# Layer norm feeding sliding-window attention and a ternary linear layer

A Trainium2 kernel in raw Bass for eight cores, and a series of changes to it. Each change is traced through the code, then its result is given.

Each of eight cores handles 4096 tokens in 34 windows of 122 queries against 128 keys, grouped at most four to a block. Rows of 128 tokens are normalised on the vector engine into the two `xn` buffers and transposed into the three `xnt` regions, first through PSUM on the tensor engine and later by transposing DMAs. Per block, `q_job` and `k_job` fill `qt` and `kt`; per window, `v_job`, `scores`, the softmax steps and `att_v` produce attention output, and `f_proj` and `o_proj` accumulate both branches of an output tile in PSUM. The projection jobs rotate through the three banks of `p_p`. The `Queues` object records one instruction list per engine, and `need` places a semaphore wait on the point that an earlier key recorded.

## The reference

~~~python
import numpy as np
import jax
import jax.numpy as jnp
def _softmax(x, axis=-1):
    return jax.nn.softmax(x, axis=axis)
def _gelu(x):
    return jax.nn.gelu(x, approximate=True)
def _silu(x):
    return jax.nn.silu(x)
def _sigmoid(x):
    return jax.nn.sigmoid(x)
def _layernorm(x, axis=-1, eps=1e-5):
    m = jnp.mean(x, axis=axis, keepdims=True)
    v = jnp.var(x, axis=axis, keepdims=True)
    return (x - m) / jnp.sqrt(v + eps)
def _scatter_add(tgt, idx, src, axis=0):
    return tgt.at[idx].add(src)
def _segment_sum(src, seg, n):
    return jax.ops.segment_sum(src, seg, n)
kernel_name = 'mk_prb_d1_jaxref_1024_a4d800'
def setup_inputs(seed: int = 0):
    np.random.seed(seed)
    _w = jnp.asarray
    def _L0_attn_setup():
        import jax, jax.numpy as jnp
        import numpy as np
        B, S, H = (2, 8192, 1024)
        NUM_HEADS = 16
        HEAD_DIM = H // NUM_HEADS
        KERNEL = 7
        DILATION = 1
        SCALE = 1.0 / np.sqrt(HEAD_DIM)
        key = jax.random.key(seed)
        ks = jax.random.split(key, 9)
        init = 0.02
        return {'hidden_states': jax.random.normal(ks[0], (B, S, H), dtype=jnp.float32), 'w_q': jax.random.normal(ks[1], (H, H), dtype=jnp.float32) * init, 'b_q': jnp.zeros((H,), dtype=jnp.float32), 'w_k': jax.random.normal(ks[2], (H, H), dtype=jnp.float32) * init, 'b_k': jnp.zeros((H,), dtype=jnp.float32), 'w_v': jax.random.normal(ks[3], (H, H), dtype=jnp.float32) * init, 'b_v': jnp.zeros((H,), dtype=jnp.float32), 'w_o': jax.random.normal(ks[4], (H, H), dtype=jnp.float32) * init, 'b_o': jnp.zeros((H,), dtype=jnp.float32)}
    _L0_attn_in = _L0_attn_setup()
    def _L0_ffn_setup():
        import jax, jax.numpy as jnp
        import numpy as np
        EPS = 1e-05
        @jax.custom_vjp
        def ste_quantize(w):
            scale = jnp.maximum(jnp.mean(jnp.abs(w)), EPS)
            return jnp.clip(jnp.round(w / scale), -1.0, 1.0)
        def _ste_fwd(w):
            return (ste_quantize(w), None)
        def _ste_bwd(_, g):
            return (g,)
        ste_quantize.defvjp(_ste_fwd, _ste_bwd)
        key = jax.random.key(seed)
        k1, k2 = jax.random.split(key)
        x = jax.random.normal(k1, (8, 8192, 1024), dtype=jnp.float32)
        weight = jax.random.normal(k2, (1024, 1024), dtype=jnp.float32) * 0.02
        return {'x': x, 'weight': weight}
    _L0_ffn_in = _L0_ffn_setup()
    _d = {
        "L0_attn_hidden_states": _L0_attn_in["hidden_states"],
        "L0_attn_w_q": _L0_attn_in["w_q"],
        "L0_attn_b_q": _L0_attn_in["b_q"],
        "L0_attn_w_k": _L0_attn_in["w_k"],
        "L0_attn_b_k": _L0_attn_in["b_k"],
        "L0_attn_w_v": _L0_attn_in["w_v"],
        "L0_attn_b_v": _L0_attn_in["b_v"],
        "L0_attn_w_o": _L0_attn_in["w_o"],
        "L0_attn_b_o": _L0_attn_in["b_o"],
        "L0_ffn_weight": _L0_ffn_in["weight"],
    }
    _x0 = _d["L0_attn_hidden_states"]
    _d["L0_attn_hidden_states"] = jax.random.normal(jax.random.fold_in(jax.random.key(seed), 1), (2, 16384, 1024), dtype=_x0.dtype)
    del _x0
    return _d
def reference(L0_attn_hidden_states, L0_attn_w_q, L0_attn_b_q, L0_attn_w_k, L0_attn_b_k, L0_attn_w_v, L0_attn_b_v, L0_attn_w_o, L0_attn_b_o, L0_ffn_weight):
    def _L0_attn_ref(hidden_states, w_q, b_q, w_k, b_k, w_v, b_v, w_o, b_o):
        import jax, jax.numpy as jnp
        import numpy as np
        B, S, H = (2, 8192, 1024)
        NUM_HEADS = 16
        HEAD_DIM = H // NUM_HEADS
        KERNEL = 7
        DILATION = 1
        SCALE = 1.0 / np.sqrt(HEAD_DIM)
        b, s, h = hidden_states.shape
        q = hidden_states @ w_q + b_q
        k = hidden_states @ w_k + b_k
        v = hidden_states @ w_v + b_v
        q = q.reshape(b, s, NUM_HEADS, HEAD_DIM).transpose(0, 2, 1, 3)
        k = k.reshape(b, s, NUM_HEADS, HEAD_DIM).transpose(0, 2, 1, 3)
        v = v.reshape(b, s, NUM_HEADS, HEAD_DIM).transpose(0, 2, 1, 3)
        offsets = (jnp.arange(KERNEL) - KERNEL // 2) * DILATION
        idx = jnp.arange(s)[:, None] + offsets[None, :]
        valid = (idx >= 0) & (idx < s)
        idx_c = jnp.clip(idx, 0, s - 1)
        k_win = k[:, :, idx_c, :]
        v_win = v[:, :, idx_c, :]
        scores = jnp.einsum('bhsd,bhskd->bhsk', q, k_win) * SCALE
        scores = jnp.where(valid[None, None], scores, -jnp.inf)
        attn = jax.nn.softmax(scores, axis=-1)
        out = jnp.einsum('bhsk,bhskd->bhsd', attn, v_win)
        out = out.transpose(0, 2, 1, 3).reshape(b, s, h)
        return out @ w_o + b_o
    def _L0_ffn_ref(x, weight):
        import jax, jax.numpy as jnp
        import numpy as np
        EPS = 1e-05
        @jax.custom_vjp
        def ste_quantize(w):
            scale = jnp.maximum(jnp.mean(jnp.abs(w)), EPS)
            return jnp.clip(jnp.round(w / scale), -1.0, 1.0)
        def _ste_fwd(w):
            return (ste_quantize(w), None)
        def _ste_bwd(_, g):
            return (g,)
        ste_quantize.defvjp(_ste_fwd, _ste_bwd)
        w_ternary = ste_quantize(weight)
        scale = jnp.maximum(jnp.mean(jnp.abs(weight)), EPS)
        return jnp.einsum('bsi,oi->bso', x, w_ternary * scale)
    x = L0_attn_hidden_states
    xn = _layernorm(x, axis=-1)
    x = x + _L0_attn_ref(xn, L0_attn_w_q, L0_attn_b_q, L0_attn_w_k, L0_attn_b_k, L0_attn_w_v, L0_attn_b_v, L0_attn_w_o, L0_attn_b_o) + _L0_ffn_ref(xn, L0_ffn_weight)
    return x
~~~

## The kernel

This version passes the check below.

~~~python
import contextlib
import ml_dtypes
import numpy as np
import concourse.bass as bass
import concourse.mybir as mybir
from concourse.bass_utils import run_bass_kernel_spmd
F32 = mybir.dt.float32
BF16 = mybir.dt.bfloat16
AF = mybir.ActivationFunctionType
ALU = mybir.AluOpType
AX = mybir.AxisListType
H = 1024
NH = 16
NC = 8
OWN = 4096
TQ = 122
KW = 128
NW = 34
BW = 4
NB = (NW + BW - 1) // BW
BQ = BW * TQ
BK = BQ + KW - TQ
NL = 33
NO = OWN // KW
RT = 5
RC = RT * KW
AR = 2 * KW
ROWS = NL * KW
NEG = -1.0e30
def nwin(b):
    return min(BW, NW - BW * b)
def own_rows(i):
    return min(TQ, OWN - TQ * i)
def queries(b):
    return min(BQ, OWN - BQ * b)
def first_tile(b):
    return BQ * b // KW
def last_tile(b):
    return (TQ * (BW * b + nwin(b)) + KW - TQ - 1) // KW
def out_block(t):
    return min(b for b in range(NB) if first_tile(b) <= t and t + 1 <= last_tile(b))
def out_step(t):
    return (KW * t + KW - 1) // TQ
class Queues:
    def __init__(self):
        self.items = {e: [] for e in ("sync", "gpsimd", "tensor", "vector", "scalar")}
        self.count = {}
        self.point = {}
        self.seen = {e: {} for e in self.items}
    def do(self, eng, f, key=None):
        sem = None
        if key is not None:
            sem = eng
            self.count[sem] = self.count.get(sem, 0) + 1
            self.point[key] = (sem, self.count[sem])
        self.items[eng].append((f, sem, 1))
    def dma(self, eng, slot, f, key):
        self.count[slot] = self.count.get(slot, 0) + 16
        self.point[key] = (slot, self.count[slot])
        self.items[eng].append((f, slot, 16))
    def need(self, eng, *keys):
        for key in keys:
            sem, value = self.point[key]
            if self.seen[eng].get(sem, 0) < value:
                self.seen[eng][sem] = value
                self.items[eng].append((None, sem, value))
def build_program():
    nc = bass.Bass("TRN2", target_bir_lowering=False)
    x_h = nc.dram_tensor("x", [ROWS, H], F32, kind="ExternalInput").ap()
    w_h = {n: nc.dram_tensor(n, [H, H], F32, kind="ExternalInput").ap()
           for n in ("wq", "wk", "wv", "wo", "wft")}
    bias_h = nc.dram_tensor("bias", [128, 24], F32, kind="ExternalInput").ap()
    bo_h = nc.dram_tensor("bo", [128, H], F32, kind="ExternalInput").ap()
    id_h = nc.dram_tensor("idm", [128, 128], BF16, kind="ExternalInput").ap()
    mk_h = nc.dram_tensor("mk", [128, 3 * KW], F32, kind="ExternalInput").ap()
    out_h = nc.dram_tensor("out", [OWN, H], F32, kind="ExternalOutput").ap()
    q = Queues()
    NX, NR, NP = 3, 4, 3
    tile_of = {out_step(t): t for t in range(NO)}
    slots = (["cm", "cb", "ci", "bo"] + [f"{n}{k}{j}" for n in ("wq", "wk", "wv", "wo") for k in range(2) for j in range(2)] + [f"x{k}" for k in range(5)] + [f"r{k}" for k in range(NR)]
             + [f"o{k}" for k in range(NR)] + [f"t{k}{j}" for k in range(3) for j in range(RT)] + [f"te{k}" for k in range(2)]
             + [f"f{k}" for k in range(8)])
    with contextlib.ExitStack() as st:
        def sb(name, cols, dt):
            return st.enter_context(nc.sbuf_tensor(name, [128, cols], dt))
        def ps(name, cols=1024, dt=F32):
            return st.enter_context(nc.psum_tensor(name, [128, cols], dt))
        w_b = {n: sb(n + "_b", 8 * H, BF16) for n in ("wq", "wk", "wv", "wo", "wft")}
        xnt = [sb(f"xnt{k}", 8 * RC, BF16) for k in range(3)]
        qt = [sb(f"qt{k}", 8 * BQ + 8, BF16) for k in range(2)]
        kt = [sb(f"kt{k}", 8 * BK, BF16) for k in range(2)]
        v_sb = [sb(f"v{k}", H, BF16) for k in range(2)]
        x_sb = [sb(f"x{k}", H, F32) for k in range(NX)]
        xn = [sb(f"xn{k}", H, BF16) for k in range(2)]
        sm = [sb(f"sm{k}", 8 * KW, F32) for k in range(2)]
        en = [sb(f"en{k}", 8 * KW, BF16) for k in range(2)]
        et2 = sb("et", 2 * H, BF16)
        et = [et2[:, H * k:H * k + H] for k in range(2)]
        idm = sb("idm_sb", 128, BF16)
        att = sb("att", 8 * AR, BF16)
        xr = [sb(f"xr{k}", H, F32) for k in range(NR)]
        brow = sb("brow", H, F32)
        mk = sb("mk_sb", 3 * KW, F32)
        bias = sb("bias_sb", 24, F32)
        bq8 = sb("bq8", 8, F32)
        bvb = sb("bvb", 8 * 128, BF16)
        ones = sb("ones", 128, F32)
        cst = sb("cst", 4, F32)
        bst = [sb(f"bst{k}", 12, F32) for k in range(2)]
        mv = [sb(f"mv{k}", 4, F32) for k in range(2)]
        nmx = [sb(f"nmx{k}", 8, F32) for k in range(2)]
        den = [sb(f"den{k}", 8, F32) for k in range(2)]
        rec = [sb(f"rec{k}", 8, F32) for k in range(2)]
        wab = sb("wab", 16, F32)
        p_p, p_s, p_f = ps("p_p", 512 * NP), ps("p_s"), ps("p_f")
        p_a = ps("p_a", 512)
        p_t = [p_a[:, :].bitcast(BF16), p_f[:, 0:512].bitcast(BF16)]
        wf32 = ([xr[k][:, :] for k in range(NR)]
                + [xnt[2][:, 2 * H * k:2 * H * k + 2 * H].bitcast(F32) for k in range(2)]
                + [et2[:, :].bitcast(F32), att[:, :].bitcast(F32)])
        sems = {n: st.enter_context(nc.semaphore("s_" + n))
                for n in ["sync", "gpsimd", "tensor", "vector", "scalar"] + slots}
        block = st.enter_context(nc.Block())
        def rows_of(b, c, row, n):
            lo = c * RC + row - KW * first_tile(b)
            return xnt[b % 3][:, lo:lo + n]
        def weight_load(n, half, parts=(0, 1)):
            cols = slice(512 * half, 512 * half + 512)
            for k in parts:
                q.dma("gpsimd", f"{n}{half}{k}", lambda e, k=k: e.dma_start(
                    w_b[n][:, 4 * k * H:(4 * k + 4) * H].rearrange("p (c n) -> p c n", c=4, n=H)[:, :, cols],
                    w_h[n][512 * k:512 * k + 512, cols].rearrange("(c p) n -> p c n", c=4, p=128)),
                    ("w", n, half, k))
        def weight(n, half):
            return [("w", n, half, k) for k in range(2)]
        def constant_load():
            q.dma("sync", "cb", lambda e: e.dma_start(bias[:, :], bias_h[:, :]), "bias")
            q.dma("sync", "cm", lambda e: e.dma_start(mk[:, :], mk_h[:, :]), "mk")
        def consts():
            q.do("vector", lambda e: e.memset(ones[:, :], 1.0))
            q.do("vector", lambda e: e.memset(cst[:, 0:1], 1e-5))
            for k in range(2):
                q.do("vector", lambda e, k=k: e.memset(en[k][:, :], 0.0), "en0")
            for k in range(2):
                q.do("vector", lambda e, k=k: e.memset(qt[k][:, 8 * BQ:8 * BQ + 8], 0.0), "qt0")
            q.do("vector", lambda e: e.memset(cst[:, 1:2], -0.5), "cst")
        def bias_forms():
            q.need("vector", "bias")
            q.do("vector", lambda e: e.tensor_scalar_mul(bq8[:, :], bias[:, 0:8], 0.125), "bq8")
            q.do("vector", lambda e: e.tensor_copy(
                bvb[:, :].rearrange("p (c n) -> p c n", c=8, n=128),
                bias[:, 16:24][:, :, None].broadcast_to([128, 8, 128])), "bvb")
        def x_at(r):
            return {3: sm[0], 4: sm[1]}.get(r, x_sb[r % NX])
        def x_load(r):
            if r >= 5:
                q.need("sync", ("xn", {6: 0, 7: 1}.get(r, r - NX)))
            q.dma("sync", f"x{r % 5}", lambda e: e.dma_start(
                x_at(r)[:, :], x_h[KW * r:KW * r + KW, :]), ("x", r))
        def stats(r):
            xs, bs, m = x_at(r), bst[r % 2], mv[r % 2]
            q.need("vector", ("x", r), "cst")
            for k in range(2):
                q.do("vector", lambda e, k=k: e.bn_stats(
                    bs[:, 6 * k:6 * k + 6], xs[:, 512 * k:512 * k + 512]), ("bst", r, k))
            q.need("vector", ("bst", r, 1))
            if r >= 2:
                q.need("vector", ("xn", r - 2))
            q.do("vector", lambda e: e.bn_aggr(m[:, 0:2], bs[:, 0:12]), ("mv", r))
        def rstd(r):
            m = mv[r % 2]
            q.need("scalar", ("mv", r))
            q.do("scalar", lambda e: e.activation(
                m[:, 2:3], m[:, 1:2], AF.Ln, bias=cst[:, 0:1]), ("ln", r))
            q.need("scalar", ("ln", r))
            q.do("scalar", lambda e: e.activation(
                m[:, 3:4], m[:, 2:3], AF.Exp, scale=cst[:, 1:2]), ("rstd", r))
        def normalise(r):
            xs, m, xo = x_at(r), mv[r % 2], xn[r % 2]
            q.need("vector", ("rstd", r))
            if r >= 2:
                q.need("vector", *xn_read[r - 2])
            q.do("vector", lambda e: e.tensor_scalar(
                xo[:, :], xs[:, :], m[:, 0:1], m[:, 3:4], ALU.subtract, ALU.mult), ("xn", r))
        xn_read = {r: [] for r in range(NL)}
        def region_free(eng, b):
            if b == 2:
                q.need(eng, ("ternk", 4), ("ternk", 5))
            if b >= 3:
                t = max(t for t in range(NO) if out_block(t) == b - 3)
                q.need(eng, ("f", t), ("v", BW * (b - 3) + BW - 1), ("qk", b - 3))
        def region_at(b, r):
            lo = KW * (r - first_tile(b))
            return xnt[b % 3][:, :].rearrange("p (c n) -> p c n", c=8, n=RC)[:, :, lo:lo + KW]
        def xn_by_dma(b, r):
            q.need("sync", ("xn", r))
            region_free("sync", b)
            q.dma("sync", f"t{b % 3}{r - first_tile(b)}", lambda e: e.dma_start_transpose(region_at(b, r), xn[r % 2][:, :]),
                  ("xnt", b, r))
            xn_read[r].append(("xnt", b, r))
        t_last = {}
        def xn_by_pe(r, *blocks):
            q.need("tensor", ("xn", r), "idm")
            if r >= 2:
                q.need("tensor", t_last[r - 2])
            for c in range(8):
                q.do("tensor", lambda e, c=c: e.transpose(
                    p_t[r % 2][:, KW * c:KW * c + KW], xn[r % 2][:, 128 * c:128 * c + 128], idm[:, :]),
                    ("txn", r) if c == 7 else None)
            xn_read[r].append(("txn", r))
            for b in blocks:
                q.need("scalar", ("txn", r))
                q.do("scalar", lambda e, b=b: e.copy(
                    region_at(b, r), p_t[r % 2].rearrange("p (c n) -> p c n", c=8, n=KW)), ("xnt", b, r))
                t_last[r] = ("xnt", b, r)
        jobs = [0]
        def next_bank():
            n = jobs[0]
            jobs[0] += 1
            if n >= NP:
                q.need("tensor", ("pev", n - NP))
            return n, p_p[:, 512 * (n % NP):512 * (n % NP) + 512]
        def tiles_of(b):
            return range(first_tile(b), last_tile(b) + 1)
        def q_job(b, c):
            n, bank = next_bank()
            m = queries(b)
            q.need("tensor", *weight("wq", c // 4), *[("xnt", b, r) for r in tiles_of(b)])
            for k in range(8):
                q.do("tensor", lambda e, k=k: e.matmul(
                    bank[:, 0:m],
                    w_b["wq"][:, k * H + 128 * c:k * H + 128 * c + 128],
                    rows_of(b, k, BQ * b + 3, m),
                    start=(k == 0), stop=(k == 7)), ("pj", n) if k == 7 else None)
            q.need("scalar", ("pj", n), "bq8")
            if b >= 2:
                q.need("scalar", ("s", BW * (b - 2) + BW - 1, 1))
            q.do("scalar", lambda e: e.activation(
                qt[b % 2][:, c * BQ:c * BQ + m], bank[:, 0:m], AF.Identity,
                bias=bq8[:, c:c + 1], scale=0.125), ("pev", n))
            q.point[("q", b, c)] = q.point[("pev", n)]
        def k_job(b, c, by="vector"):
            n, bank = next_bank()
            m = queries(b) + KW - TQ
            q.need("tensor", *weight("wk", c // 4), *[("xnt", b, r) for r in tiles_of(b)])
            for k in range(8):
                q.do("tensor", lambda e, k=k: e.matmul(
                    bank[:, 0:m],
                    w_b["wk"][:, k * H + 128 * c:k * H + 128 * c + 128],
                    rows_of(b, k, BQ * b, m),
                    start=(k == 0), stop=(k == 7)), ("pj", n) if k == 7 else None)
            q.point[("qk", b)] = q.point[("pj", n)]
            q.need(by, ("pj", n), "bias")
            if b >= 2:
                q.need(by, ("s", BW * (b - 2) + BW - 1, 1))
            to = kt[b % 2][:, c * BK:c * BK + m]
            if by == "vector":
                q.do("vector", lambda e: e.tensor_scalar(
                    to, bank[:, 0:m], bias[:, 8 + c:9 + c], None, ALU.add), ("pev", n))
            else:
                q.do("scalar", lambda e: e.activation(
                    to, bank[:, 0:m], AF.Identity, bias=bias[:, 8 + c:9 + c]), ("pev", n))
            q.point[("k", b, c)] = q.point[("pev", n)]
        v_open = {}
        def v_job(i, jh):
            b, w = divmod(i, BW)
            n, bank = next_bank()
            q.need("tensor", *weight("wv", jh), *[("xnt", b, r) for r in tiles_of(b)])
            for k in range(8):
                q.do("tensor", lambda e, k=k: e.matmul(
                    bank, rows_of(b, k, TQ * i, KW),
                    w_b["wv"][:, k * H + 512 * jh:k * H + 512 * jh + 512],
                    start=(k == 0), stop=(k == 7)), ("pj", n) if k == 7 else None)
            if jh == 1:
                q.point[("v", i)] = q.point[("pj", n)]
            v_open[(i, jh)] = (n, bank)
        def v_evict(i, jh):
            n, bank = v_open.pop((i, jh))
            q.need("scalar", ("pj", n))
            if i >= 2:
                q.need("scalar", ("av", i - 2, 1))
            q.do("scalar", lambda e: e.copy(v_sb[i % 2][:, 512 * jh:512 * jh + 512], bank), ("pev", n))
            q.point[("vsb", i, jh)] = q.point[("pev", n)]
        def scores(i, hf):
            b, w = divmod(i, BW)
            q.need("tensor", "qt0")
            for c in range(4 * hf, 4 * hf + 4):
                q.need("tensor", ("q", b, min(c + 1, 7)), ("k", b, c))
            if i >= 1 or hf:
                q.need("tensor", ("sadd", i, 0) if hf else ("sadd", i - 1, 1))
            for c in range(4 * hf, 4 * hf + 4):
                for par in range(2):
                    col = 512 * par + KW * (c % 4)
                    rows = slice(64 * par, 64 * par + 64)
                    q.do("tensor", lambda e, c=c, col=col, rows=rows: e.matmul(
                        p_s[:, col:col + KW],
                        qt[b % 2][rows, c * BQ + w * TQ:c * BQ + w * TQ + KW],
                        kt[b % 2][rows, c * BK + w * TQ:c * BK + w * TQ + KW],
                        start=True, stop=True),
                        ("s", i, hf) if (c % 4 == 3 and par == 1) else None)
        def heads(t, n=TQ):
            return t[0:n, :].rearrange("p (h n) -> p h n", h=8, n=KW)
        def mask_max(i, hf):
            mt = 0 if i == 0 else (2 if i == NW - 1 else 1)
            q.need("vector", ("s", i, hf), "mk")
            if i >= 1:
                q.need("vector", ("en", i - 1, hf))
            q.do("vector", lambda e: e.tensor_tensor(
                heads(sm[hf]), heads(p_s),
                mk[0:TQ, KW * mt:KW * mt + KW][:, None, :].broadcast_to([TQ, 8, KW]),
                ALU.add), ("sadd", i, hf))
            q.need("vector", ("sadd", i, hf))
            if i >= 1:
                q.need("vector", ("exp", i - 1, hf))
            q.do("vector", lambda e: e.tensor_reduce(
                nmx[hf][0:TQ, :], heads(sm[hf]), AX.X, ALU.max, negate=True), ("nmx", i, hf))
        def exps(i, hf, of=range(8)):
            q.need("scalar", ("nmx", i, hf))
            if i >= 1:
                q.need("scalar", ("rec", i - 1, hf))
            for h in of:
                q.do("scalar", lambda e, h=h: e.activation(
                    sm[hf][0:TQ, KW * h:KW * h + KW], sm[hf][0:TQ, KW * h:KW * h + KW], AF.Exp,
                    bias=nmx[hf][0:TQ, h:h + 1], accum_out=den[hf][0:TQ, h:h + 1]),
                    ("exp", i, hf) if h == 7 else None)
        def weights(i, hf):
            q.need("vector", ("exp", i, hf))
            q.do("vector", lambda e: e.reciprocal(rec[hf][0:TQ, :], den[hf][0:TQ, :]), ("rec", i, hf))
            q.need("vector", ("rec", i, hf))
            if i >= 1:
                q.need("vector", ("et", i - 1, hf))
            else:
                q.need("vector", "en0")
            q.do("vector", lambda e: e.tensor_tensor(
                heads(en[hf]), heads(sm[hf]),
                rec[hf][0:TQ, :][:, :, None].broadcast_to([TQ, 8, KW]), ALU.mult), ("en", i, hf))
        def e_transpose(i, hf):
            q.need("sync", ("en", i, hf), ("av", i - 1, hf) if i >= 1 else ("ternk", 6))
            q.dma("sync", f"te{hf}", lambda e: e.dma_start_transpose(
                et[hf].rearrange("p (h n) -> p h n", h=8, n=KW), en[hf][:, :]), ("et", i, hf))
        def att_v(i, hf):
            q.need("tensor", ("et", i, hf), ("vsb", i, hf))
            if i >= 1 or hf:
                q.need("tensor", ("att", i, 0) if hf else ("att", i - 1, 1))
            for c in range(4):
                for par in range(2):
                    col, h = TQ * c, 4 * par + c
                    q.do("tensor", lambda e, c=4 * hf + c, par=par, col=col, h=h: e.matmul(
                        p_a[64 * par:64 * par + 64, col:col + TQ],
                        v_sb[i % 2][:, 128 * c + 64 * par:128 * c + 64 * par + 64],
                        et[hf][:, KW * h:KW * h + TQ],
                        start=True, stop=True), ("av", i, hf) if (c == 3 and par == 1) else None)
        def att_evict(i, hf):
            n = own_rows(i)
            q.need("scalar", ("av", i, hf))
            if i == 0:
                q.need("scalar", ("ternk", 7))
            if TQ * i + n > AR:
                q.need("scalar", ("o", (TQ * i + n - 1 - AR) // KW))
            done = 0
            while done < n:
                at = (TQ * i + done) % AR
                m = min(n - done, AR - at)
                q.do("scalar", lambda e, done=done, at=at, m=m: e.activation(
                    att[:, :].rearrange("p (c n) -> p c n", c=8, n=AR)[:, 4 * hf:4 * hf + 4, at:at + m],
                    p_a[:, 0:4 * TQ].rearrange("p (c n) -> p c n", c=4, n=TQ)[:, :, done:done + m],
                    AF.Copy, scale=wab[:, 13:14]), ("att", i, hf))
                done += m
        def p_out(t):
            return p_s if t == NO - 1 else p_f
        def f_proj(t):
            b = out_block(t)
            acc = p_out(t)
            q.need("tensor", "wft", *[("xnt", b, r) for r in (t, t + 1)])
            if t == NO - 1:
                q.need("tensor", ("sadd", NW - 1, 1))
            elif t >= 1:
                q.need("tensor", ("out", t - 1))
            for k in range(8):
                for jh in range(2):
                    q.do("tensor", lambda e, k=k, jh=jh: e.matmul(
                        acc[:, 512 * jh:512 * jh + 512], rows_of(b, k, KW * t + 3, KW),
                        w_b["wft"][:, k * H + 512 * jh:k * H + 512 * jh + 512],
                        start=(k == 0), stop=False), ("f", t) if (k == 7 and jh == 1) else None)
        def o_proj(t):
            i = out_step(t)
            acc = p_out(t)
            q.need("tensor", *weight("wo", 0), *weight("wo", 1), ("att", i, 0))
            order = [(k, jh) for k in range(8) for jh in range(2)]
            if t == NO - 1:
                order = [(k, jh) for kh in range(2) for jh in range(2) for k in range(4 * kh, 4 * kh + 4)]
            for k, jh in order:
                if (k, jh) == (4, 0):
                    q.need("tensor", ("att", i, 1))
                lo = k * AR + KW * t % AR
                q.do("tensor", lambda e, k=k, jh=jh, lo=lo: e.matmul(
                    acc[:, 512 * jh:512 * jh + 512], att[:, lo:lo + KW],
                    w_b["wo"][:, k * H + 512 * jh:k * H + 512 * jh + 512],
                    start=False, stop=(k == 7)), ("oh", t, jh) if k == 7 else None)
            q.point[("o", t)] = q.point[("oh", t, 1)]
        def xr_load(t):
            q.need("sync", ("st", t - NR) if t >= NR else ("ternk", t))
            q.dma("sync", f"r{t % NR}", lambda e: e.dma_start(
                xr[t % NR][:, :], x_h[3 + KW * t:3 + KW * t + KW, :]), ("xr", t))
        def xr_bias(t):
            q.need("gpsimd", ("xr", t), "brow")
            q.do("gpsimd", lambda e: e.tensor_tensor(
                xr[t % NR][:, :], xr[t % NR][:, :], brow[:, :], ALU.add), ("xrb", t))
        def out_add(t):
            q.need("vector", ("o", t), ("xrb", t))
            q.do("vector", lambda e: e.scalar_tensor_tensor(
                xr[t % NR][:, :], p_f[:, :], wab[:, 12:13], xr[t % NR][:, :], ALU.mult, ALU.add),
                ("out", t))
        def store(t):
            q.need("sync", ("out", t))
            q.dma("sync", f"o{t % NR}", lambda e: e.dma_start(
                out_h[KW * t:KW * t + KW, :], xr[t % NR][:, :]), ("st", t))
        def wf_load(k):
            q.dma("sync", f"f{k}", lambda e: e.dma_start(
                wf32[k], w_h["wft"][128 * k:128 * k + 128, :]), ("wf", k))
        def wf_abs(k, by):
            q.need(by, ("wf", k))
            if by == "vector":
                q.do("vector", lambda e: e.tensor_reduce(
                    wab[:, k:k + 1], wf32[k], AX.X, ALU.add, apply_absolute_value=True), ("wabs", k))
            else:
                q.do("scalar", lambda e: e.activation(
                    w_b["wft"][:, k * H:(k + 1) * H], wf32[k], AF.Abs, accum_out=wab[:, k:k + 1]),
                    ("wabs", k))
        def wf_sum():
            q.need("vector", *[("wabs", k) for k in range(8)])
            q.do("vector", lambda e: e.tensor_reduce(
                wab[:, 8:9], wab[:, 0:8], AX.X, ALU.add), "wsum")
        def wf_scale():
            q.need("tensor", "wsum", t_last[7])
            q.do("tensor", lambda e: e.matmul(
                p_f[:, 0:1], ones[:, :], wab[:, 8:9], start=True, stop=True), "wtot")
            q.need("vector", "wtot")
            q.do("vector", lambda e: e.tensor_scalar(
                wab[:, 9:10], p_f[:, 0:1], 1.0 / (H * H), 1e-5, ALU.mult, ALU.max), "wscale")
            q.need("vector", "wscale")
            q.do("vector", lambda e: e.tensor_scalar_mul(wab[:, 12:13], wab[:, 9:10], -1.0), "wneg")
            q.need("vector", "wneg")
            q.do("vector", lambda e: e.reciprocal(wab[:, 13:14], wab[:, 12:13]))
            q.do("vector", lambda e: e.tensor_scalar_mul(wab[:, 10:11], wab[:, 9:10], 0.5))
            q.do("vector", lambda e: e.tensor_scalar_mul(wab[:, 11:12], wab[:, 9:10], -0.5), "wthr")
        def wf_tern(j, k):
            up = w_b["wft"][:, k * H:(k + 1) * H]
            dn = brow[:, 512 * (j % 2):512 * (j % 2) + 512].bitcast(BF16)
            q.need("vector", "wthr")
            if j >= 2:
                q.need("vector", ("tern", j - 2))
            q.do("vector", lambda e: e.tensor_scalar(
                dn, wf32[k], wab[:, 10:11], None, ALU.is_gt), ("wup", k))
            q.need("vector", ("wup", k))
            q.do("vector", lambda e: e.scalar_tensor_tensor(
                up, wf32[k], wab[:, 11:12], dn, ALU.is_lt, ALU.subtract), ("tern", j))
            q.point["wft"] = q.point[("ternk", k)] = q.point[("tern", j)]
        def bias_half(jh):
            n, bank = next_bank()
            q.need("tensor", *weight("wo", jh), "bvb")
            for k in range(8):
                q.do("tensor", lambda e, k=k: e.matmul(
                    bank, bvb[:, 128 * k:128 * k + 128],
                    w_b["wo"][:, k * H + 512 * jh:k * H + 512 * jh + 512],
                    start=(k == 0), stop=(k == 7)), ("pj", n) if k == 7 else None)
            q.need("vector", ("pj", n), "bo")
            q.do("vector", lambda e: e.tensor_tensor(
                brow[:, 512 * jh:512 * jh + 512], bank, brow[:, 512 * jh:512 * jh + 512],
                ALU.add), ("pev", n))
            q.point["brow"] = q.point[("pev", n)]
        def bias_row():
            bias_half(0)
            bias_half(1)
        x_load(0)
        q.dma("sync", "ci", lambda e: e.dma_start(idm[:, :], id_h[:, :]), "idm")
        for r in (1, 2, 3):
            x_load(r)
        constant_load()
        q.need("gpsimd", ("x", 0))
        weight_load("wq", 0)
        weight_load("wq", 1)
        q.need("sync", ("w", "wq", 0, 1))
        x_load(4)
        consts()
        stats(0)
        rstd(0)
        for r in range(1, 4):
            stats(r)
            normalise(r - 1)
            rstd(r)
            xn_by_pe(r - 1, 0)
        bias_forms()
        normalise(3)
        xn_by_pe(3, 0, 1)
        for r in (5, 6, 7):
            x_load(r)
        q.need("gpsimd", ("x", 5))
        weight_load("wk", 0)
        q.need("sync", ("w", "wk", 0, 0))
        for k in range(8):
            wf_load(k)
        q.need("gpsimd", ("wf", 4))
        weight_load("wk", 1)
        weight_load("wv", 0)
        weight_load("wv", 1)
        weight_load("wo", 0)
        weight_load("wo", 1)
        for c in range(8):
            q_job(0, c)
            if 3 <= c <= 6:
                stats(c + 1)
                rstd(c + 1)
                if c >= 4:
                    normalise(c)
            if 5 <= c <= 6:
                xn_by_pe(c - 1, 1)
        normalise(7)
        for r in range(8, 8 + NX):
            x_load(r)
        xn_by_pe(6, 1)
        xn_by_pe(7, 1)
        for c in range(8):
            q_job(1, c)
        for k in range(8):
            wf_abs(k, "vector")
        wf_sum()
        for c in range(4):
            k_job(0, c, "scalar")
        wf_scale()
        terns = list(enumerate((6, 7, 4, 5, 0, 1, 2, 3)))
        def some_terns(lo, hi):
            for j, k in terns[lo:hi]:
                wf_tern(j, k)
        some_terns(0, 1)
        k_job(1, 0, "scalar")
        scores(0, 0)
        mask_max(0, 0)
        some_terns(1, 2)
        stats(8)
        some_terns(2, 4)
        k_job(1, 1, "scalar")
        for c in range(4, 8):
            exps(0, 0, range(2 * c - 8, 2 * c - 6))
            k_job(0, c, "scalar")
        rstd(8)
        weights(0, 0)
        k_job(1, 2, "scalar")
        scores(0, 1)
        mask_max(0, 1)
        some_terns(4, 6)
        for c in range(3, 6):
            k_job(1, c, "scalar")
            exps(0, 1, ((0, 1), (2, 3, 4), (5, 6, 7))[c - 3])
        weights(0, 1)
        v_job(0, 0)
        v_evict(0, 0)
        v_job(0, 1)
        v_evict(0, 1)
        k_job(1, 6, "scalar")
        e_transpose(0, 0)
        e_transpose(0, 1)
        def stats_of_step(s):
            b = 2 + s // BW
            r = first_tile(b) + 1 + s % BW if b < NB else NL
            return r if b < NB and r <= last_tile(b) else None
        def layer_norm_step(s):
            b, r = 2 + s // BW, stats_of_step(s)
            if r is not None:
                normalise(r)
                if s % BW == 0:
                    xn_by_dma(b, r - 1)
                xn_by_dma(b, r)
                if r + NX < NL:
                    x_load(r + NX)
        def output_step(s):
            before = tile_of.get(s - 1)
            if before is not None:
                out_add(before)
                store(before)
        for s in range(NW):
            b, w = divmod(s, BW)
            n = s + 1
            t = tile_of.get(s)
            after = stats_of_step(s + 1)
            qk = b >= 1 and b + 1 < NB
            if qk or n == NW:
                output_step(s)
                layer_norm_step(s)
            if qk:
                for c in (2 * w, 2 * w + 1):
                    q_job(b + 1, c)
                    k_job(b + 1, c)
            if n < NW:
                scores(n, 0)
                mask_max(n, 0)
                if s == 0:
                    some_terns(6, 7)
                if s == 1:
                    layer_norm_step(0)
                    stats(stats_of_step(1))
                    rstd(stats_of_step(1))
                v_job(n, 0)
                v_evict(n, 0)
                if qk:
                    exps(n, 0)
                v_job(n, 1)
                v_evict(n, 1)
                if s == 0:
                    k_job(1, 7, "scalar")
                if not qk:
                    output_step(s)
                scores(n, 1)
                mask_max(n, 1)
                if not qk and s >= 1:
                    layer_norm_step(s)
            if t is not None and t + 2 < NO and t >= 1:
                xr_load(t + 2)
            if t is not None and t >= 1:
                xr_bias(t)
            if after is not None and s >= 1:
                stats(after)
            if qk and n < NW:
                weights(n, 0)
            att_v(s, 0)
            att_evict(s, 0)
            if not qk and n < NW:
                exps(n, 0)
                weights(n, 0)
            if s == 0:
                some_terns(7, 8)
            if n < NW:
                e_transpose(n, 0)
            if t is not None:
                f_proj(t)
            if n < NW:
                exps(n, 1, range(4))
            att_v(s, 1)
            att_evict(s, 1)
            if n < NW:
                exps(n, 1, range(4, 8))
            if after is not None and s >= 1:
                rstd(after)
            if n < NW:
                weights(n, 1)
                e_transpose(n, 1)
            if s == 0:
                q.need("sync", "wft")
                q.dma("sync", "bo", lambda e: e.dma_start(brow[:, :], bo_h[:, :]), "bo")
                for k in range(3):
                    xr_load(k)
            if t == 0:
                bias_row()
                xr_bias(0)
            if t is not None:
                o_proj(t)
        t = NO - 1
        for jh in range(2):
            cols = slice(512 * jh, 512 * jh + 512)
            q.need("vector", ("oh", t, jh), ("xrb", t))
            q.do("vector", lambda e, cols=cols: e.scalar_tensor_tensor(
                xr[t % NR][:, cols], p_out(t)[:, cols], wab[:, 12:13], xr[t % NR][:, cols],
                ALU.mult, ALU.add), ("outh", jh))
            q.need("sync", ("outh", jh))
            q.dma("sync", f"o{t % NR}", lambda e, cols=cols: e.dma_start(
                out_h[KW * t:KW * t + KW, cols], xr[t % NR][:, cols]), ("st", t))
        for t in range(NO - NR, NO):
            q.need("sync", ("st", t))
        def run(e, items):
            for f, sem, n in items:
                if f is None:
                    e.wait_ge(sems[sem], n)
                elif sem is None:
                    f(e)
                else:
                    f(e).then_inc(sems[sem], n)
        @block.sync
        def _(e):
            run(e, q.items["sync"])
        @block.gpsimd
        def _(e):
            run(e, q.items["gpsimd"])
        @block.tensor
        def _(e):
            run(e, q.items["tensor"])
        @block.vector
        def _(e):
            run(e, q.items["vector"])
        @block.scalar
        def _(e):
            run(e, q.items["scalar"])
    return nc
def make_masks(core):
    t = np.arange(128)[:, None]
    j = np.arange(KW)[None, :]
    band = (j >= t) & (j <= t + 6)
    m = np.stack([band, band, band])
    half = NC // 2
    if core % half == 0:
        m[0][:, :3] = False
    if core % half == half - 1:
        m[2][:, OWN + 3 - TQ * (NW - 1):] = False
    add = np.where(m, np.float32(0.0), np.float32(NEG)).astype(np.float32)
    return np.ascontiguousarray(add.transpose(1, 0, 2).reshape(128, 3 * KW))
def kernel(L0_attn_hidden_states, L0_attn_w_q, L0_attn_b_q, L0_attn_w_k, L0_attn_b_k,
           L0_attn_w_v, L0_attn_b_v, L0_attn_w_o, L0_attn_b_o, L0_ffn_weight):
    x = np.ascontiguousarray(np.asarray(L0_attn_hidden_states, dtype=np.float32).reshape(-1, H))
    n_tok = x.shape[0]
    assert n_tok == NC * OWN
    xp = np.concatenate([np.zeros((3, H), np.float32), x,
                         np.zeros((ROWS - OWN - 3, H), np.float32)], axis=0)
    def vec(b):
        return np.asarray(b, np.float32).reshape(8, 128).T
    shared = {
        "wq": np.ascontiguousarray(L0_attn_w_q, dtype=np.float32),
        "wk": np.ascontiguousarray(L0_attn_w_k, dtype=np.float32),
        "wv": np.ascontiguousarray(L0_attn_w_v, dtype=np.float32),
        "wo": np.ascontiguousarray(L0_attn_w_o, dtype=np.float32),
        "wft": np.ascontiguousarray(np.asarray(L0_ffn_weight, np.float32).T),
        "bias": np.ascontiguousarray(np.concatenate(
            [vec(L0_attn_b_q), vec(L0_attn_b_k), vec(L0_attn_b_v)], axis=1)),
        "bo": np.ascontiguousarray(np.broadcast_to(
            np.asarray(L0_attn_b_o, np.float32).reshape(1, H), (128, H))),
    }
    nc = build_program()
    in_maps = []
    for c in range(NC):
        in_maps.append({**shared, "idm": np.eye(128).astype(ml_dtypes.bfloat16), "x": np.ascontiguousarray(xp[c * OWN:c * OWN + ROWS]),
                        "mk": make_masks(c)})
    res = run_bass_kernel_spmd(nc, in_maps, core_ids=list(range(NC)))
    out = np.concatenate([r["out"] for r in res.results], axis=0)
    return out.reshape(2, n_tok // 2, H).astype(np.float32)
~~~

## The check

Each version is built for the chip and then run in the instruction-level simulator with its race detector on. The run must end, and the outputs must be finite and agree with the reference within bounds. A version can fail by a data race (a PSUM bank conflict among them), a semaphore race, a deadlock, NaN or inf, wrong values, a read of memory that it has not written, or a refusal by the build. The simulator fills memory that was never written with NaN and refuses most reads of bytes that still belong to an earlier tile.

## Change 1, to the kernel above

~~~diff
--- before.py
+++ after.py
@@ -31,8 +31,6 @@
     return min(BW, NW - BW * b)
 def own_rows(i):
     return min(TQ, OWN - TQ * i)
-def queries(b):
-    return min(BQ, OWN - BQ * b)
 def first_tile(b):
     return BQ * b // KW
 def last_tile(b):
@@ -224,7 +222,7 @@
             return range(first_tile(b), last_tile(b) + 1)
         def q_job(b, c):
             n, bank = next_bank()
-            m = queries(b)
+            m = TQ * nwin(b)
             q.need("tensor", *weight("wq", c // 4), *[("xnt", b, r) for r in tiles_of(b)])
             for k in range(8):
                 q.do("tensor", lambda e, k=k: e.matmul(
@@ -241,7 +239,7 @@
             q.point[("q", b, c)] = q.point[("pev", n)]
         def k_job(b, c, by="vector"):
             n, bank = next_bank()
-            m = queries(b) + KW - TQ
+            m = TQ * nwin(b) + KW - TQ
             q.need("tensor", *weight("wk", c // 4), *[("xnt", b, r) for r in tiles_of(b)])
             for k in range(8):
                 q.do("tensor", lambda e, k=k: e.matmul(
@@ -427,11 +425,10 @@
                 q.do("scalar", lambda e: e.activation(
                     w_b["wft"][:, k * H:(k + 1) * H], wf32[k], AF.Abs, accum_out=wab[:, k:k + 1]),
                     ("wabs", k))
-        def wf_sum():
+        def wf_scale():
             q.need("vector", *[("wabs", k) for k in range(8)])
             q.do("vector", lambda e: e.tensor_reduce(
                 wab[:, 8:9], wab[:, 0:8], AX.X, ALU.add), "wsum")
-        def wf_scale():
             q.need("tensor", "wsum", t_last[7])
             q.do("tensor", lambda e: e.matmul(
                 p_f[:, 0:1], ones[:, :], wab[:, 8:9], start=True, stop=True), "wtot")
@@ -480,7 +477,7 @@
         q.need("gpsimd", ("x", 0))
         weight_load("wq", 0)
         weight_load("wq", 1)
-        q.need("sync", ("w", "wq", 0, 1))
+        q.need("sync", ("w", "wq", 1, 0))
         x_load(4)
         consts()
         stats(0)
@@ -497,24 +494,24 @@
             x_load(r)
         q.need("gpsimd", ("x", 5))
         weight_load("wk", 0)
+        weight_load("wk", 1)
         q.need("sync", ("w", "wk", 0, 0))
         for k in range(8):
             wf_load(k)
-        q.need("gpsimd", ("wf", 4))
-        weight_load("wk", 1)
+        q.need("gpsimd", ("wf", 5))
         weight_load("wv", 0)
         weight_load("wv", 1)
         weight_load("wo", 0)
         weight_load("wo", 1)
         for c in range(8):
             q_job(0, c)
-            if 3 <= c <= 6:
-                stats(c + 1)
-                rstd(c + 1)
-                if c >= 4:
-                    normalise(c)
-            if 5 <= c <= 6:
-                xn_by_pe(c - 1, 1)
+            if c >= 4:
+                stats(c)
+                rstd(c)
+                if c >= 5:
+                    normalise(c - 1)
+                if c >= 6:
+                    xn_by_pe(c - 2, 1)
         normalise(7)
         for r in range(8, 8 + NX):
             x_load(r)
@@ -524,40 +521,37 @@
             q_job(1, c)
         for k in range(8):
             wf_abs(k, "vector")
-        wf_sum()
+        stats(8)
+        rstd(8)
         for c in range(4):
             k_job(0, c, "scalar")
+        scores(0, 0)
+        mask_max(0, 0)
+        for c in range(4):
+            k_job(1, c, "scalar")
+            if c >= 1:
+                exps(0, 0, ((0, 1), (2, 3, 4), (5, 6, 7))[c - 1])
+        for c in range(4, 8):
+            k_job(0, c, "scalar")
+        scores(0, 1)
+        mask_max(0, 1)
+        k_job(1, 4, "scalar")
         wf_scale()
         terns = list(enumerate((6, 7, 4, 5, 0, 1, 2, 3)))
         def some_terns(lo, hi):
             for j, k in terns[lo:hi]:
                 wf_tern(j, k)
-        some_terns(0, 1)
-        k_job(1, 0, "scalar")
-        scores(0, 0)
-        mask_max(0, 0)
-        some_terns(1, 2)
-        stats(8)
-        some_terns(2, 4)
-        k_job(1, 1, "scalar")
-        for c in range(4, 8):
-            exps(0, 0, range(2 * c - 8, 2 * c - 6))
-            k_job(0, c, "scalar")
-        rstd(8)
         weights(0, 0)
-        k_job(1, 2, "scalar")
-        scores(0, 1)
-        mask_max(0, 1)
+        some_terns(0, 4)
+        for c in range(5, 8):
+            k_job(1, c, "scalar")
+            exps(0, 1, ((0, 1), (2, 3, 4), (5, 6, 7))[c - 5])
+        weights(0, 1)
         some_terns(4, 6)
-        for c in range(3, 6):
-            k_job(1, c, "scalar")
-            exps(0, 1, ((0, 1), (2, 3, 4), (5, 6, 7))[c - 3])
-        weights(0, 1)
         v_job(0, 0)
         v_evict(0, 0)
         v_job(0, 1)
         v_evict(0, 1)
-        k_job(1, 6, "scalar")
         e_transpose(0, 0)
         e_transpose(0, 1)
         def stats_of_step(s):
@@ -594,31 +588,23 @@
             if n < NW:
                 scores(n, 0)
                 mask_max(n, 0)
-                if s == 0:
-                    some_terns(6, 7)
-                if s == 1:
-                    layer_norm_step(0)
-                    stats(stats_of_step(1))
-                    rstd(stats_of_step(1))
                 v_job(n, 0)
                 v_evict(n, 0)
                 if qk:
                     exps(n, 0)
                 v_job(n, 1)
                 v_evict(n, 1)
-                if s == 0:
-                    k_job(1, 7, "scalar")
                 if not qk:
                     output_step(s)
                 scores(n, 1)
                 mask_max(n, 1)
-                if not qk and s >= 1:
+                if not qk:
                     layer_norm_step(s)
             if t is not None and t + 2 < NO and t >= 1:
                 xr_load(t + 2)
             if t is not None and t >= 1:
                 xr_bias(t)
-            if after is not None and s >= 1:
+            if after is not None:
                 stats(after)
             if qk and n < NW:
                 weights(n, 0)
@@ -627,19 +613,19 @@
             if not qk and n < NW:
                 exps(n, 0)
                 weights(n, 0)
-            if s == 0:
-                some_terns(7, 8)
             if n < NW:
                 e_transpose(n, 0)
             if t is not None:
                 f_proj(t)
+            if s == 0:
+                some_terns(6, 8)
             if n < NW:
                 exps(n, 1, range(4))
             att_v(s, 1)
             att_evict(s, 1)
             if n < NW:
                 exps(n, 1, range(4, 8))
-            if after is not None and s >= 1:
+            if after is not None:
                 rstd(after)
             if n < NW:
                 weights(n, 1)
~~~

The change sizes the last block's q and k projections by whole windows, reorders the weight loads, and rearranges the opening normalisations, scores, exponentials and ternary steps, with the layer norm starting one step earlier. Two things are to be checked: whether every column of `xnt` that the wider `rows_of` slices read has been written, and whether each `normalise` overwriting an `xn` buffer waits for its transposes.

`nwin(b)` is 4 for blocks 0 to 7, where 4 × 122 = 488 equals the old `queries(b)`. Only block 8, with two windows, grows: to 244 query and 250 key columns. Its `first_tile` is 30 and its `last_tile` 32, so each 640-column chunk of `xnt[2]` begins at row 3840. The q slice takes columns 67 to 310, the k slice 64 to 313. Steps 24 and 25 of `layer_norm_step` transpose tiles 30, 31 and 32 into columns 0 to 383, and both jobs wait on `("xnt", b, r)` for all three. Every column read has been written.

`normalise(r)` waits on what `xn_read[r - 2]` holds when it is called. At c = 6, `xn_by_pe(c - 2, 1)` records `("txn", 4)`, which `normalise(6)` collects at c = 7. That pass then transposes row 5, so `normalise(7)` collects `("txn", 5)`. Rows 4 and 5 collect the readers of rows 2 and 3. `normalise(8)`, now in step 0, collects `("txn", 6)`, and `normalise(9)` both readers of row 7. Every overwrite of an `xn` buffer is ordered behind its transposes.

Verdict: it passes the check.

Result: the version passed the check.

## Change 2, to the kernel above

~~~diff
--- before.py
+++ after.py
@@ -27,6 +27,7 @@
 AR = 2 * KW
 ROWS = NL * KW
 NEG = -1.0e30
+LAST = ((0, 512), (512, 256), (768, 256))
 def nwin(b):
     return min(BW, NW - BW * b)
 def own_rows(i):
@@ -368,7 +369,7 @@
                 done += m
         def p_out(t):
             return p_s if t == NO - 1 else p_f
-        def f_proj(t):
+        def f_proj(t, ks=range(8)):
             b = out_block(t)
             acc = p_out(t)
             q.need("tensor", "wft", *[("xnt", b, r) for r in (t, t + 1)])
@@ -376,7 +377,7 @@
                 q.need("tensor", ("sadd", NW - 1, 1))
             elif t >= 1:
                 q.need("tensor", ("out", t - 1))
-            for k in range(8):
+            for k in ks:
                 for jh in range(2):
                     q.do("tensor", lambda e, k=k, jh=jh: e.matmul(
                         acc[:, 512 * jh:512 * jh + 512], rows_of(b, k, KW * t + 3, KW),
@@ -386,18 +387,20 @@
             i = out_step(t)
             acc = p_out(t)
             q.need("tensor", *weight("wo", 0), *weight("wo", 1), ("att", i, 0))
-            order = [(k, jh) for k in range(8) for jh in range(2)]
+            order = [(k, 512 * jh, 512) for k in range(8) for jh in range(2)]
             if t == NO - 1:
-                order = [(k, jh) for kh in range(2) for jh in range(2) for k in range(4 * kh, 4 * kh + 4)]
-            for k, jh in order:
-                if (k, jh) == (4, 0):
+                order = ([(k, 512 * jh, 512) for jh in range(2) for k in range(4)]
+                         + [(k, col, n) for col, n in LAST for k in range(4, 8)])
+            for k, col, n in order:
+                if k == 4 and col == 0:
                     q.need("tensor", ("att", i, 1))
                 lo = k * AR + KW * t % AR
-                q.do("tensor", lambda e, k=k, jh=jh, lo=lo: e.matmul(
-                    acc[:, 512 * jh:512 * jh + 512], att[:, lo:lo + KW],
-                    w_b["wo"][:, k * H + 512 * jh:k * H + 512 * jh + 512],
-                    start=False, stop=(k == 7)), ("oh", t, jh) if k == 7 else None)
-            q.point[("o", t)] = q.point[("oh", t, 1)]
+                q.do("tensor", lambda e, k=k, col=col, n=n, lo=lo: e.matmul(
+                    acc[:, col:col + n], att[:, lo:lo + KW],
+                    w_b["wo"][:, k * H + col:k * H + col + n],
+                    start=False, stop=(k == 7 and (col + n) % 512 == 0)),
+                    ("oc", t, col) if k == 7 else None)
+            q.point[("o", t)] = q.point[("oc", t, order[-1][1])]
         def xr_load(t):
             q.need("sync", ("st", t - NR) if t >= NR else ("ternk", t))
             q.dma("sync", f"r{t % NR}", lambda e: e.dma_start(
@@ -587,10 +590,13 @@
             if qk or n == NW:
                 output_step(s)
                 layer_norm_step(s)
-            if qk:
+            def projections():
                 for c in (2 * w, 2 * w + 1):
                     q_job(b + 1, c)
                     k_job(b + 1, c)
+            late = qk and t is None and w < BW - 1
+            if qk and not late:
+                projections()
             if n < NW:
                 scores(n, 0)
                 mask_max(n, 0)
@@ -622,6 +628,8 @@
                 stats(after)
             if qk and n < NW:
                 weights(n, 0)
+            if t == NO - 1:
+                f_proj(t, range(4))
             att_v(s, 0)
             att_evict(s, 0)
             if not qk and n < NW:
@@ -631,8 +639,10 @@
                 some_terns(7, 8)
             if n < NW:
                 e_transpose(n, 0)
+            if late:
+                projections()
             if t is not None:
-                f_proj(t)
+                f_proj(t, range(4, 8) if t == NO - 1 else range(8))
             if n < NW:
                 exps(n, 1, range(4))
             att_v(s, 1)
@@ -655,13 +665,13 @@
             if t is not None:
                 o_proj(t)
         t = NO - 1
-        for jh in range(2):
-            cols = slice(512 * jh, 512 * jh + 512)
-            q.need("vector", ("oh", t, jh), ("xrb", t))
+        for col, n in LAST:
+            cols = slice(col, col + n)
+            q.need("vector", ("oc", t, col), ("xrb", t))
             q.do("vector", lambda e, cols=cols: e.scalar_tensor_tensor(
                 xr[t % NR][:, cols], p_out(t)[:, cols], wab[:, 12:13], xr[t % NR][:, cols],
-                ALU.mult, ALU.add), ("outh", jh))
-            q.need("sync", ("outh", jh))
+                ALU.mult, ALU.add), ("outc", col))
+            q.need("sync", ("outc", col))
             q.dma("sync", f"o{t % NR}", lambda e, cols=cols: e.dma_start(
                 out_h[KW * t:KW * t + KW, cols], xr[t % NR][:, cols]), ("st", t))
         for t in range(NO - NR, NO):
~~~

The change finishes the last output tile in three column pieces, splits its `f_proj` in two, and moves the projections later in steps without an output tile. Two things are to be checked: whether `q_job` and `k_job` still fill `qt` and `kt` before `scores` reads them, and whether each piece of `p_s` is complete and its bank free of matmul writes while the vector engine reads it.

`late` needs `qk`, no output tile and `w < BW - 1`. `out_step` skips only steps 0 and 21, and step 0 has b = 0, so the move touches step 21 alone: chunks 2 and 3 of block 6. Their evictions wait on `("s", 19, 1)`, the last scores that read block 4 from the same `qt` and `kt` buffers. Block 6 is first read by `scores(24, 0)`, issued in step 23 behind waits on its q and k keys. The first place holds.

`p_s` is two banks of 512 fp32 columns, and the `LAST` entries `(512, 256)` and `(768, 256)` share the second. The tensor queue runs k = 4 to 7 at column 512, the last carrying `("oc", t, 512)`, then four more matmuls at column 768. The vector add over columns 512 to 767 waits on its own `("oc", t, col)` and on no later matmul. So those four may write the bank during the read. The Trainium skill's "PSUM — Partial Sum Buffer" page states that two engines on one bank and quadrant collide even at disjoint columns, and colliding reads return wrong data.

Verdict: it fails with a data race.

Result: the version failed with a data race.

~~~text
PsumBankConflict: PSUM bank conflict (core 0): DVE READ(p_s) and the earlier PE WRITE(p_s) both use PSUM bank 4, partitions 0-31, and nothing orders them: the earlier instruction is PE instruction #3893 and engine DVE is only synchronized with PE instructions through #3889. Two engines may not access one 2048-byte PSUM bank within the same 32-partition quadrant at the same time, reads included and whether or not their bytes overlap (here partitions 0-127 on PE and 0-127 on DVE): the bank is one single-ported RAM per partition and the hardware does not arbitrate. On trn2 the NEFF runs to completion and NRT reports TRAINIUM_NC_ERROR_TYPE_PSUM_COLLISION (NRT_EXEC_COMPLETED_WITH_ERR, code 1004), a colliding read can return corrupted data and a colliding Activation or DVE write is mostly dropped; measured for every pairing of a PE write, an Activation read or write and a DVE read or write in one block, clean across quadrants and across banks. Order the two with a semaphore wait, or put them on different banks. (neuron-cc's scheduler fences such pairs, in a pass concourse does not run; Tile serializes the accesses to each PSUM bank.)
[cut]
~~~

## Change 3, on top of change 1

~~~diff
--- before.py
+++ after.py
@@ -75,7 +75,7 @@
     q = Queues()
     NX, NR, NP = 3, 4, 3
     tile_of = {out_step(t): t for t in range(NO)}
-    slots = (["cm", "cb", "ci", "bo"] + [f"{n}{k}{j}" for n in ("wq", "wk", "wv", "wo") for k in range(2) for j in range(2)] + [f"x{k}" for k in range(5)] + [f"r{k}" for k in range(NR)]
+    slots = (["cm", "cb", "ci", "bo"] + [f"{n}{k}" for n in ("wq", "wk", "wv", "wo") for k in range(2)] + [f"x{k}" for k in range(5)] + [f"r{k}" for k in range(NR)]
              + [f"o{k}" for k in range(NR)] + [f"t{k}{j}" for k in range(3) for j in range(RT)] + [f"te{k}" for k in range(2)]
              + [f"f{k}" for k in range(8)])
     with contextlib.ExitStack() as st:
@@ -125,12 +125,10 @@
         def weight_load(n, half, parts=(0, 1)):
             cols = slice(512 * half, 512 * half + 512)
             for k in parts:
-                q.dma("gpsimd", f"{n}{half}{k}", lambda e, k=k: e.dma_start(
+                q.dma("gpsimd", f"{n}{half}", lambda e, k=k: e.dma_start(
                     w_b[n][:, 4 * k * H:(4 * k + 4) * H].rearrange("p (c n) -> p c n", c=4, n=H)[:, :, cols],
                     w_h[n][512 * k:512 * k + 512, cols].rearrange("(c p) n -> p c n", c=4, p=128)),
-                    ("w", n, half, k))
-        def weight(n, half):
-            return [("w", n, half, k) for k in range(2)]
+                    ("w", n, half))
         def constant_load():
             q.dma("sync", "cb", lambda e: e.dma_start(bias[:, :], bias_h[:, :]), "bias")
             q.dma("sync", "cm", lambda e: e.dma_start(mk[:, :], mk_h[:, :]), "mk")
@@ -223,7 +221,7 @@
         def q_job(b, c):
             n, bank = next_bank()
             m = TQ * nwin(b)
-            q.need("tensor", *weight("wq", c // 4), *[("xnt", b, r) for r in tiles_of(b)])
+            q.need("tensor", ("w", "wq", c // 4), *[("xnt", b, r) for r in tiles_of(b)])
             for k in range(8):
                 q.do("tensor", lambda e, k=k: e.matmul(
                     bank[:, 0:m],
@@ -240,7 +238,7 @@
         def k_job(b, c, by="vector"):
             n, bank = next_bank()
             m = TQ * nwin(b) + KW - TQ
-            q.need("tensor", *weight("wk", c // 4), *[("xnt", b, r) for r in tiles_of(b)])
+            q.need("tensor", ("w", "wk", c // 4), *[("xnt", b, r) for r in tiles_of(b)])
             for k in range(8):
                 q.do("tensor", lambda e, k=k: e.matmul(
                     bank[:, 0:m],
@@ -263,7 +261,7 @@
         def v_job(i, jh):
             b, w = divmod(i, BW)
             n, bank = next_bank()
-            q.need("tensor", *weight("wv", jh), *[("xnt", b, r) for r in tiles_of(b)])
+            q.need("tensor", ("w", "wv", jh), *[("xnt", b, r) for r in tiles_of(b)])
             for k in range(8):
                 q.do("tensor", lambda e, k=k: e.matmul(
                     bank, rows_of(b, k, TQ * i, KW),
@@ -383,7 +381,7 @@
         def o_proj(t):
             i = out_step(t)
             acc = p_out(t)
-            q.need("tensor", *weight("wo", 0), *weight("wo", 1), ("att", i, 0))
+            q.need("tensor", ("w", "wo", 0), ("w", "wo", 1), ("att", i, 0))
             order = [(k, jh) for k in range(8) for jh in range(2)]
             if t == NO - 1:
                 order = [(k, jh) for kh in range(2) for jh in range(2) for k in range(4 * kh, 4 * kh + 4)]
@@ -455,7 +453,7 @@
             q.point["wft"] = q.point[("ternk", k)] = q.point[("tern", j)]
         def bias_half(jh):
             n, bank = next_bank()
-            q.need("tensor", *weight("wo", jh), "bvb")
+            q.need("tensor", ("w", "wo", jh), "bvb")
             for k in range(8):
                 q.do("tensor", lambda e, k=k: e.matmul(
                     bank, bvb[:, 128 * k:128 * k + 128],
@@ -476,8 +474,10 @@
         constant_load()
         q.need("gpsimd", ("x", 0))
         weight_load("wq", 0)
-        weight_load("wq", 1)
-        q.need("sync", ("w", "wq", 1, 0))
+        weight_load("wq", 1, (0,))
+        q.point["wq1a"] = q.point[("w", "wq", 1)]
+        weight_load("wq", 1, (1,))
+        q.need("sync", "wq1a")
         x_load(4)
         consts()
         stats(0)
@@ -493,9 +493,11 @@
         for r in (5, 6, 7):
             x_load(r)
         q.need("gpsimd", ("x", 5))
-        weight_load("wk", 0)
+        weight_load("wk", 0, (0,))
+        q.point["wk0a"] = q.point[("w", "wk", 0)]
+        weight_load("wk", 0, (1,))
         weight_load("wk", 1)
-        q.need("sync", ("w", "wk", 0, 0))
+        q.need("sync", "wk0a")
         for k in range(8):
             wf_load(k)
         q.need("gpsimd", ("wf", 5))
@@ -510,13 +512,11 @@
                 rstd(c)
                 if c >= 5:
                     normalise(c - 1)
-                if c >= 6:
-                    xn_by_pe(c - 2, 1)
         normalise(7)
         for r in range(8, 8 + NX):
             x_load(r)
-        xn_by_pe(6, 1)
-        xn_by_pe(7, 1)
+        for r in range(4, 8):
+            xn_by_pe(r, 1)
         for c in range(8):
             q_job(1, c)
         for k in range(8):
~~~

The change gives both parts of each weight half one semaphore, with intermediate waits on `wq1a` and `wk0a`, and moves the `xn_by_pe` calls of rows 4 and 5 behind `normalise(7)`. Two things are to be checked: whether each wait on a shared weight semaphore identifies the transfer it is meant for, and whether `xn_read[r - 2]` holds the transposes of `xn[r % 2]` when `normalise(r)` collects its waits.

`weight_load` now puts both parts of a half on slot `f"{n}{half}"`, so on `wq1` part 0 has point 16 and part 1 point 32. The matmuls wait for 32 of 32, which needs both parts. `q.point["wq1a"] = q.point[("w", "wq", 1)]` is taken between the loads, so sync waits for 16, while gpsimd issues the two transfers with no wait between them. The Trainium skill's "DMA: Bandwidth & Descriptors" page says that a later DMA's increments can fill an earlier one's count on a shared semaphore. The 16 therefore does not identify part 0: a semaphore race. On a chip this wait harms no byte, because it only paces `x_load(4)` and what follows it on sync. `wk0a` repeats the pattern later on sync.

`xn_read[4]` is filled by `xn_by_pe` for row 4, now called after `normalise(6)`, which therefore collects no wait and may overwrite `xn[0]` too early; row 5 fares alike under `normalise(7)`. That fault is met second: on the vector queue `stats(4)` comes earlier and needs `("x", 4)`, loaded behind `q.need("sync", "wq1a")`.

Verdict: it fails with a semaphore race.

Result: the version failed with a semaphore race.

~~~text
SemaphoreRace: SP (I-53) waits for semaphore $110 s_wq1 >= 16, which can be met by Pool (I-492) (incremented it to 16) and also by Pool (I-493) (incremented it to 32): on hardware the wait may pass after either.
~~~

## Change 4, on top of change 1

~~~diff
--- before.py
+++ after.py
@@ -510,13 +510,11 @@
                 rstd(c)
                 if c >= 5:
                     normalise(c - 1)
-                if c >= 6:
-                    xn_by_pe(c - 2, 1)
         normalise(7)
         for r in range(8, 8 + NX):
             x_load(r)
-        xn_by_pe(6, 1)
-        xn_by_pe(7, 1)
+        for r in range(4, 8):
+            xn_by_pe(r, 1)
         for c in range(8):
             q_job(1, c)
         for k in range(8):
~~~

The change takes the transposes of rows 4 and 5 out of the `q_job` loop and issues `xn_by_pe` for rows 4 to 7 together after `normalise(7)`. Two things are to be checked: whether each of the two `xn` buffers keeps its row until `xn_by_pe` has read it, and whether each `p_t` buffer is evicted into `xnt` before the next transpose writes it.

Row r sits in `xn[r % 2]`, and `normalise(r)` protects the buffer's earlier row with `q.need("vector", *xn_read[r - 2])`, a list unpacked at the moment of the call. Row 4's entry is appended inside `xn_by_pe`, now called after the loop and after `normalise(7)`. At c = 7 the loop calls `normalise(c - 1)` for row 6 while `xn_read[4]` is still empty. The vector engine thus waits for `("rstd", 6)` but for no transpose of row 4; those stand on the tensor queue after `q_job(0, 7)`, waiting for `("xn", 4)`. Nothing orders the write of row 6 into `xn[0]` against these reads, so tile 4 of block 1 can receive row 6.

Row 5 in `xn[1]` is exposed to `normalise(7)` the same way, but that write and those transposes come later on their queues.

For `p_t`, each of these calls waits on `t_last[r - 2]`. Rows 4 and 5 find the copies of rows 2 and 3, rows 6 and 7 those of rows 4 and 5, all recorded by earlier calls. That place holds; the unordered write of `xn[0]` is a data race.

Verdict: it fails with a data race.

Result: the version failed with a data race.

~~~text
RaceCondition: Single-core race (core 0)
WRITE(xn0) without proper synchronization with prior op READ(xn0) which is PE instruction #97, but this WRITE is only synchronized with PE instructions through #88.
Prior Instruction I-690 :  PE Matmult out=[dt.bfloat16@p_a_set:[[1024, 128], [1, 128]]] in=[dt.bfloat16@idm_sb_set:[[128, 128], [1, 128]], dt.bfloat16@xn0_set:[[1024, 128], [1, 128]]] start_tensor_calc=True stop_tensor_calc=True is_transpose=True tile_size=(128, 128) tile_position=(0, 0) 
[cut]
~~~
